# A change to a kernel

A Trainium2 kernel in raw Bass. Each change is traced through the code before it is run; then its result is given, and at the end why.

## The inputs

From the reference program:

~~~python
kernel_name = 'mk_decoder_postln_d1_seqx_r4_9ea57d'
~~~

The reference program's inputs, by name, type and shape:

~~~text
x: float32 [8, 256, 512]
ctx_2048: float32 [8, 256, 512]
mask_BxS2_ik0: int32 [8, 256]
L0_attn_W_Q: float32 [16, 512, 128]
L0_attn_W_K: float32 [16, 512, 128]
L0_attn_W_V: float32 [16, 512, 128]
L0_attn_W_O: float32 [16, 128, 512]
L0_attn_b_Q: float32 [16, 128]
L0_attn_b_K: float32 [16, 128]
L0_attn_b_V: float32 [16, 128]
L0_attn_b_O: float32 [512]
L0_xattn_Wq: float32 [512, 512]
L0_xattn_bq: float32 [512]
L0_xattn_Wk: float32 [512, 512]
L0_xattn_bk: float32 [512]
L0_xattn_Wv: float32 [512, 512]
L0_xattn_bv: float32 [512]
L0_xattn_Wo: float32 [512, 512]
L0_xattn_bo: float32 [512]
L0_xattn_ln_gamma: float32 [512]
L0_xattn_ln_beta: float32 [512]
L0_xattn_residual_scale: float32 []
L0_ffn_w1: float32 [2048, 512]
L0_ffn_b1: float32 [2048]
L0_ffn_gamma: float32 [2048]
L0_ffn_beta: float32 [2048]
L0_ffn_w2: float32 [512, 2048]
L0_ffn_b2: float32 [512]
~~~

## The kernel

This version passes the check below. Parts that the changes do not touch are left out, as marked.

~~~python
from contextlib import ExitStack
import concourse.bass as bass
from concourse import mybir
F32 = mybir.dt.float32
F32R = mybir.dt.float32r
BF16 = mybir.dt.bfloat16
I32 = mybir.dt.int32
ALU = mybir.AluOpType
ACT = mybir.ActivationFunctionType
AX_X = mybir.AxisListType.X
P = 128
def decoder_layer(nc, T, out):
    B, S, D = T["x"].shape
    HEADS = T["w_self"].shape[0] * 2
    GROUPS = HEADS // 2
    TILES = B * S // P
    PAIRS = B // 2
    CH = D // P
# ... lines 19 to 23 left out
    XD = D // XH
    CROSS_SCALE = 1.0 / float(XD) ** 0.5
    F = T["w1"].shape[2]
    FCH = F // P
    LN_EPS = 1e-5
    ROUND = 1.5 * 2.0 ** 23
    ctx = ExitStack()
    with ctx:
        def sem(name):
            return ctx.enter_context(nc.semaphore(name))
        def keep(name, shape, dt=F32):
            return ctx.enter_context(nc.sbuf_tensor(name, shape, dt))
        acc = keep("acc", [P, TILES, D])
        ident = keep("ident", [P, P])
# ... lines 38 to 43 left out
        psum = ctx.enter_context(nc.psum_tensor("psum", [P, 8 * 512], F32))
        bank = [psum[:, i * 512:(i + 1) * 512] for i in range(8)]
        xmax = keep("xmax", [P, TILES])
        recips = keep("recips", [P, TILES, 6], BF16)
        bias_rows = keep("bias_rows", [6, F], BF16)
# ... lines 49 to 90 left out
def self_attention(nc, T, env, keep):
    (acc, ident, bank, const_in, acc_in, o_added, UNITS, CH, D, W, S, LW, PAIRS, GROUPS, TILES,
     SELF_SCALE) = (env[n] for n in (
         "acc ident bank const_in acc_in o_added UNITS CH D W S LW PAIRS GROUPS TILES SELF_SCALE").split())
    F, recips, bias_rows = (env[n] for n in "F recips bias_rows".split())
# ... lines 96 to 100 left out
    psQ, psK, psV, psO, psS0, psS1, psT, psZ = bank
    psS = (psS0, psS1)
    with ExitStack() as ctx:
        def sem(name):
            return keep.enter_context(nc.semaphore(name))
        def sb(name, shape, dt=F32):
            return ctx.enter_context(nc.sbuf_tensor(name, shape, dt))
# ... lines 108 to 132 left out
        xT_in = [sem(f"xT_in{i}") for i in range(PAIRS)]
# ... lines 134 to 164 left out
        b1 = sb("b1", [P, 3, F // P])
        b1_parts = sb("b1_parts", [P, 3, F // P], BF16)
        def live(t, lag):
            return not isinstance(t, int) or 0 <= t - lag < UNITS
# ... lines 169 to 184 left out
        def o_bank(m):
            return psQ if isinstance(m, int) and m >= 2 * UNITS - 8 and m % 2 == 1 else psO
        def o_live(t, k):
            return live(t, 4) if k % 2 == 0 else live(t, 5)
        def sync(sp):
            xT = T["xT"]
            stages = [(stage[:, n % STG, :], T["w_self"][0, n], stage_in[n % STG]) for n in range(PIECES)]
            windows = [(acc[:, 4 * w:4 * w + 4, :], xT[:, :, w * W:(w + 1) * W], xT_in[w]) for w in range(PAIRS)]
            consts = [(dst[:], src, const_in) for dst, src in (
                (qk_bias, T["qk_bias"]), (cos, T["cos"]), (sin, T["sin"]), (tri, T["tri"]),
                (ident, T["ident"]), (v_bias, T["v_bias"].partition_broadcast(P)))]
# ... lines 196 to 205 left out
            pieces = nc.dram_tensor("b1_pieces", [3, F], BF16, kind="Internal").ap()
# ... lines 207 to 211 left out
            sp.dma_start(acc[:], T["x"].rearrange("b (j p) d -> p (b j) d", p=P)).then_inc(acc_in, 16)
# ... lines 213 to 216 left out
        def tensor(pe):
            def three(ps, pairs):
                last = None
                for n, (ah, al, bh, bl) in enumerate(pairs):
                    pe.matmul(ps, ah, bh, start=n == 0, stop=False)
                    pe.matmul(ps, ah, bl, start=False, stop=False)
                    last = pe.matmul(ps, al, bh, start=False, stop=n == len(pairs) - 1)
                return last
# ... lines 225 to 236 left out
            def project_v(t, k):
# ... lines 238 to 241 left out
                for j in range(2):
# ... lines 243 to 245 left out
                    last = three(psV[:, j * 256:(j + 1) * 256],
                                 [(x_hi[:, c, tok], x_lo[:, c, tok], wv[c][0], wv[c][1]) for c in range(CH)])
                last.then_inc(v_proj, 1)
# ... lines 249 to 257 left out
            def turn(u, b):
# ... lines 259 to 262 left out
                for n in range(3):
                    last = pe.transpose(psT[:, n * P:(n + 1) * P], p[:, b, n * P:(n + 1) * P], ident[:])
                last.then_inc(turned, 1)
            def mix(u, k, b):
# ... lines 267 to 274 left out
                last = pe.matmul(psZ[:, o + P:o + S], v[:, w % 2, 2 * b + 1, h * P:(h + 1) * P],
                                 pT[:, b, S:LW], start=False, stop=True)
                if b == 1:
                    last.then_inc(z_mm, 1)
# ... lines 279 to 320 left out
        def vector(dve):
            def split_x(w):
                for c in range(CH):
                    dve.wait_ge(x_rounded, w * CH + c + 1)
                    tok = slice(w * W, (w + 1) * W)
                    nc.vector.tensor_tensor(x_lo[:, c, tok], acc[:, w * CH + c, :], x_hi[:, c, tok].bitcast(F32),
                                            ALU.subtract).then_inc(x_split, 1)
            def split_bias():
# ... lines 329 to 331 left out
                nc.vector.tensor_tensor(b1[:, 1, :], b1[:, 0, :], b1_parts[:, 0, :], ALU.subtract).then_inc(b1_split, 1)
# ... lines 333 to 335 left out
                nc.vector.tensor_tensor(b1[:, 2, :], b1[:, 1, :], b1_parts[:, 1, :], ALU.subtract).then_inc(b1_split, 1)
# ... lines 337 to 341 left out
            def mask_and_max(u, b):
                dve.wait_ge(scores, u * 2 + b + 1)
                wait(dve, abs_ready, (u - 1) * 2 + b + 1)
                nc.vector.scalar_tensor_tensor(s[:, b, :], psS[b][:, 0:LW], SELF_SCALE, tri[:],
                                               ALU.mult, ALU.mult).then_inc(s_ready, 1)
# ... lines 347 to 352 left out
            def rope(t, k, which, g2):
# ... lines 354 to 356 left out
                bias = qk_bias[:, which, g2]
                for o, i, tab, dst in ((slice(0, P), slice(0, P), cos, rope_a),
# ... lines 359 to 361 left out
                    last = nc.vector.scalar_tensor_tensor(
                        dst[o, which, :].rearrange("p (b s) -> p b s", b=2),
                        ps[i, :].rearrange("p (b s) -> p b s", b=2), bias[i],
                        tab[i, :].unsqueeze(1).broadcast_to([n, 2, S]), ALU.add, ALU.mult)
                last.then_inc(qk_turned, 1)
            def times_sign(u, b):
                dve.wait_ge(e_ready, u * 2 + b + 1)
                wait(dve, turned, (u - 1) * 2 + b + 1)
                nc.vector.tensor_tensor(p[:, b, :], e[:, b, :], sgn[:, b, :], ALU.mult).then_inc(p_ready, 1)
            def invert(u, b):
                dve.wait_ge(total_ready, u * 2 + b + 1)
                nc.vector.tensor_scalar(total_e[:, b, :], total[:, b, :], 1e-6, None, ALU.add
# ... lines 374 to 377 left out
            def v_out(u, k, vb):
# ... lines 379 to 381 left out
                nc.vector.tensor_tensor(v[:, w % 2, 2 * h:2 * h + 2, :],
                                        psV[:, :].rearrange("p (j n) -> p j n", j=2),
                                        vb.unsqueeze(1).broadcast_to([P, 2, 256]), ALU.add
                                        ).then_inc(v_ready, 1)
            def z_low(u, k):
# ... lines 387 to 390 left out
                nc.vector.tensor_tensor(z_lo[:, w % 2, h, :], psZ[:, :], z_hi[:, w % 2, h, :].bitcast(F32),
                                        ALU.subtract).then_inc(z_ready, 1)
            def add_output(t, k, j):
# ... lines 394 to 398 left out
                tile = acc[:, 4 * w + first + j, :]
                nc.vector.tensor_tensor(tile, o_bank(n + j)[:, :], tile, ALU.add).then_inc(o_added, 1)
# ... lines 401 to 430 left out
        def scalar(act):
            def round_x(w):
                act.wait_ge(xT_in[w], 16)
                for c in range(CH):
                    nc.scalar.copy(x_hi[:, c, w * W:(w + 1) * W], acc[:, w * CH + c, :]).then_inc(x_rounded, 1)
# ... lines 436 to 441 left out
            def exps(u, b):
                act.wait_ge(max_ready, u * 2 + b + 1)
                act.wait_ge(abs_ready, u * 2 + b + 1)
                nc.scalar.activation(e[:, b, 0:P], e[:, b, 0:P], ACT.Exp, bias=neg_max[:, b, 0:1])
                nc.scalar.activation(e[:, b, P:LW], e[:, b, P:LW], ACT.Exp, bias=neg_max[:, b, 1:2]
# ... lines 447 to 453 left out
            def take_turned(u, b):
                act.wait_ge(turned, u * 2 + b + 1)
                wait(act, z_mm, u)
                nc.scalar.copy(pT[:, b, :], psT[:, 0:LW]).then_inc(pT_ready, 1)
# ... lines 458 to 482 left out
            round_x(0)
            for n in range(STG):
                round_piece(0, n)
            round_x(1)
            for n in range(STG, PIECES):
                round_piece(0, n)
            def emit(t, k, i):
# ... lines 490 to 506 left out
                if isinstance(t, int) and t + 2 < PAIRS:
                    round_x(t + 2)
            slots(act, emit)
        def gpsimd(pool):
            def split_low(n, g_done):
                pool.wait_ge(w_rounded, g_done + (n + 1))
                nc.gpsimd.tensor_tensor(w_lo[:, n, :], stage[:, n % STG, :], w_hi[:, n, :].bitcast(F32),
                                        ALU.subtract).then_inc(w_ready, 1)
            def add_rope(t, k, which):
                pool.wait_ge(qk_turned, t * 2 + which + 1)
                wait(pool, scores, (t - 2) * 2 + 2)
                nc.gpsimd.tensor_tensor(qk[:, k % 2, which, :], rope_a[:, which, :], rope_b[:, which, :],
                                        ALU.add).then_inc(qk_ready, 1)
            def norm(u, b):
                pool.wait_ge(inv_ready, u * 2 + b + 1)
                for rows, cols in ((0, slice(0, P)), (1, slice(P, LW))):
                    n = cols.stop - cols.start
                    last = nc.gpsimd.tensor_tensor(p[:, b, cols], p[:, b, cols],
                                                   inv[:, b, rows:rows + 1].broadcast_to([P, n]), ALU.mult)
                last.then_inc(p_normed, 1)
# ... lines 527 to 536 left out
            def emit(t, k, i):
# ... lines 538 to 546 left out
                elif live(t, 0):
# ... lines 548 to 556 left out
def cross_attention(nc, T, env, keep):
    (acc, ident, bank, o_added, x2_ready, B, CH, D, S, TILES, CROSS_SCALE, LN_EPS, UNITS) = (env[n] for n in (
        "acc ident bank o_added x2_ready B CH D S TILES CROSS_SCALE LN_EPS UNITS").split())
# ... lines 560 to 563 left out
    H = P // HEADS_IN
    ATTEND_DONE = TILES * 8
    psS, psA, psP, psO = bank[0:4], bank[4], (bank[5], bank[6]), bank[7]
    LIMIT = 50.0
    v_proj = env["shared_sems"]["v_proj"]
    with ExitStack() as ctx:
        def sem(name):
            return keep.enter_context(nc.semaphore(name))
        def sb(name, shape, dt=F32):
            return ctx.enter_context(nc.sbuf_tensor(name, shape, dt))
# ... lines 574 to 577 left out
        x1 = sb("x1", [P, 2, D])
# ... lines 579 to 582 left out
        b_o = sb("b_o", [P, D])
        vb = sb("vb", [P, D])
        ob = sb("ob", [P, D])
# ... lines 586 to 589 left out
        y = sb("y", [P, 2, D])
        qT = sb("qT", [P, 2, CH, S])
        kT = sb("kT", [P, 2, CH, S])
        v = sb("xv", [P, 2, 2, D])
# ... lines 594 to 600 left out
        gamma = sb("gamma", [P, D])
        beta = sb("beta", [P, D])
# ... lines 603 to 667 left out
        def live(b, back=0):
            return not isinstance(b, int) or 0 <= b - back < B
# ... lines 670 to 693 left out
        def tensor(pe):
            def three(ps, pairs):
                for n, (ah, al, bh, bl) in enumerate(pairs):
                    pe.matmul(ps, ah, bh, start=n == 0, stop=False)
                    pe.matmul(ps, ah, bl, start=False, stop=False)
                    last = pe.matmul(ps, al, bh, start=False, stop=n == len(pairs) - 1)
                return last
# ... lines 701 to 703 left out
            def project_k(b, o):
# ... lines 705 to 710 left out
                elif o == 1:
                    wait(pe, kq_out, b * 8)
                elif o == 2:
# ... lines 714 to 725 left out
            def turn_x(b, j):
                pe.wait_ge(x1_ready, b * 2 + j + 1)
                if j == 0:
                    pe.wait_ge(kq_out, b * 8 + 4)
                else:
                    pe.wait_ge(v_out, b * 2 + 2)
                for c in range(CH):
                    last = pe.transpose(psP[j][:, c * P:(c + 1) * P],
                                        x1[:, j, c * P:(c + 1) * P], ident[:])
                last.then_inc(t_mm, 1)
            def project_q(b, o):
# ... lines 737 to 740 left out
                elif o >= 2:
# ... lines 742 to 747 left out
            def score(b, par, c):
# ... lines 749 to 752 left out
                for kt in range(2):
                    for h in range(HEADS_IN):
                        rows = slice(h * H, (h + 1) * H)
                        last = pe.matmul(psS[h][:, kt * S:(kt + 1) * S], kT[rows, par, c, kt * P:(kt + 1) * P],
                                         qT[rows, par, c, :], start=True, stop=True)
                last.then_inc(s_mm, 1)
            def mix(b, par, c):
# ... lines 760 to 769 left out
                for h in range(HEADS_IN):
                    last = pe.matmul(psA[h * H:(h + 1) * H, S:2 * S], ones[:], e_sum[:, h, :], start=True, stop=True,
                                     tile_position=(0, h * H))
                last.then_inc(av_mm, 1)
            def output(b, par, j):
# ... lines 775 to 784 left out
                three((psP[1] if final else psO)[:, :], [(o_hi[:, par, c, tok], o_lo[:, par, c, tok], w_hi[:, O_ + c, :], w_lo[:, O_ + c, :])
                                  for c in range(CH)]).then_inc(o_mm, 1)
            def emit(b, par):
                for i in range(CH):
                    if live(b):
                        score(b, par, i)
                    if i == 2 and live(b + 1):
                        turn_x(b + 1, 0)
                        turn_x(b + 1, 1)
# ... lines 794 to 805 left out
        def vector(dve):
# ... lines 807 to 813 left out
            nc.vector.tensor_scalar(mask[:, :, 1], mask[:, :, 0], -1.0, LIMIT, ALU.add, ALU.mult).then_inc(consts, 1)
            nc.vector.tensor_tensor(rs2[:], rs[:], rs[:], ALU.mult).then_inc(consts, 1)
            nc.vector.tensor_scalar(q_bias_s[:], q_bias[:], CROSS_SCALE, None, ALU.mult).then_inc(consts, 1)
# ... lines 817 to 823 left out
            def norm(b, c):
# ... lines 825 to 830 left out
                nc.vector.scalar_tensor_tensor(o32[:, c % 2, :], psA[:, 0:S], 1.0 / (1.0 + 1e-8), inv[:],
                                               ALU.mult, ALU.mult).then_inc(normed, 1)
            def take_v(b, par, j):
                dve.wait_ge(v_mm, b * 2 + j + 1)
                nc.vector.tensor_tensor(v[:, par, j, :], psP[j][:, :], vb[:], ALU.add).then_inc(v_out, 1)
            def take_x(b, j):
                dve.wait_ge(t_rounded, b * 2 + j + 1)
                tok = slice(j * P, (j + 1) * P)
                nc.vector.tensor_tensor(x_lo[:, :, tok], psP[j][:, :].rearrange("p (c t) -> p c t", c=CH),
                                        x_hi[:, :, tok].bitcast(F32), ALU.subtract).then_inc(t_out, 1)
# ... lines 841 to 848 left out
            def guard_variance(n, b):
                dve.wait_ge(aggr_done[n], b * 2 + 2)
                wait(dve, rooted[n], b)
                if n == 1:
                    nc.vector.tensor_scalar(guard[:, n, :], mv[:, n, :, 1], rs2[:], LN_EPS, ALU.mult, ALU.add
                                            ).then_inc(guarded[n], 1)
                else:
                    nc.vector.tensor_scalar(guard[:, n, :], mv[:, n, :, 1], LN_EPS, None, ALU.add
                                            ).then_inc(guarded[n], 1)
            def x1_statistics(b):
                for j in range(2):
                    dve.wait_ge(biased, b * 2 + j + 1)
                    statistics(0, b, j, acc[:, tile_at(b, j), :], (x1_ready, b * 2))
                guard_variance(0, b)
            def x1_norm(b):
                dve.wait_ge(rooted[0], b + 1)
                wait(dve, x1_kept, b * 2)
                for j in range(2):
                    nc.vector.tensor_scalar(x1[:, j, :], acc[:, tile_at(b, j), :], mv[:, 0, j, 0:1],
                                            rstd[:, 0, j:j + 1], ALU.subtract, ALU.mult).then_inc(x1_ready, 1)
            def take_y(b, par, j):
                dve.wait_ge(o_mm, b * 2 + j + 1)
                wait(dve, summed, b * 2)
                ps = psP[1] if isinstance(b, int) and (b, j) == (B - 1, 1) else psO
                nc.vector.tensor_tensor(y[:, j, :], ps[:, :], ob[:], ALU.add).then_inc(y_out, 1)
# ... lines 874 to 877 left out
            def scale_y(b, par):
                dve.wait_ge(rooted[1], b + 1)
                wait(dve, z_done, b * 2)
                nc.vector.tensor_scalar(rstd_s[:], rstd[:, 1, :], rs[:], None, ALU.mult).then_inc(scaled, 1)
                dve.wait_ge(scaled, b + 1)
                for j in range(2):
                    nc.vector.tensor_scalar(y[:, j, :], y[:, j, :], mv[:, 1, j, 0:1], rstd_s[:, j:j + 1],
                                            ALU.subtract, ALU.mult).then_inc(z_done, 1)
            def finish_last():
                tile, res = y[:, 1, :], acc[:, TILES - 1, :]
                dve.wait_ge(z_done, TILES)
                nc.vector.tensor_tensor(tile, tile, gamma[:], ALU.mult).then_inc(last_step, 1)
                dve.wait_ge(x1_kept, TILES)
                dve.wait_ge(last_step, 1)
                nc.vector.tensor_tensor(tile, tile, beta[:], ALU.add).then_inc(last_step, 1)
                dve.wait_ge(last_step, 2)
                nc.vector.tensor_tensor(res, res, tile, ALU.add).then_inc(last_step, 1)
# ... lines 895 to 897 left out
                statistics(2, B - 1, 0, acc[:, TILES - 2, :], (x2_ready, (B - 1) * 2), TILES - 1)
                guard_variance(2, B - 1)
            def sum_statistics(b):
                for j in range(2):
                    dve.wait_ge(summed, b * 2 + j + 1)
                    statistics(2, b, j, acc[:, tile_at(b, j), :], (x2_ready, b * 2))
                guard_variance(2, b)
            def x2_norm(b):
                dve.wait_ge(rooted[2], b + 1)
                for j in range(2):
                    nc.vector.tensor_scalar(acc[:, tile_at(b, j), :], acc[:, tile_at(b, j), :], mv[:, 2, j, 0:1],
                                            rstd[:, 2, j:j + 1], ALU.subtract, ALU.mult).then_inc(x2_ready, 1)
            def x2_max(b):
                for j in range(2):
                    dve.wait_ge(x2_ready, b * 2 + j + 1)
                    nc.vector.tensor_reduce(xmax[:, bass.ds(b * 2 + j, 1)], acc[:, tile_at(b, j), :], AX_X, ALU.max,
                                            apply_absolute_value=True).then_inc(x_maxed, 1)
            def emit(b, par):
                for i in range(CH):
                    if live(b):
                        clip(b, i)
                    if i == 2 and live(b + 1):
                        take_x(b + 1, 0)
                        take_x(b + 1, 1)
# ... lines 922 to 925 left out
                    if isinstance(b, int) and b == -1 and i == 2:
                        for n in range(O_, PIECES):
                            dve.wait_ge(w_rounded, n + 1)
                            nc.vector.tensor_tensor(w_lo[:, n, :], stage[:, n % STG, :],
                                                    w_hi[:, n, :].bitcast(F32), ALU.subtract).then_inc(wo_ready, 1)
# ... lines 931 to 945 left out
                    if i == 2:
# ... lines 947 to 950 left out
                        elif live(b, 2):
# ... lines 952 to 956 left out
        def scalar(act):
# ... lines 958 to 971 left out
            def take_k(b, par, o):
                act.wait_ge(kq_mm, b * 8 + o + 1)
                nc.scalar.activation(kT[:, par, o, :], psP[(0, 1, 1, 0)[o]][:, 0:S], ACT.Identity,
                                     bias=k_bias[:, o:o + 1]).then_inc(kq_out, 1)
            def take_q(b, par, o):
                act.wait_ge(kq_mm, b * 8 + 4 + o + 1)
                nc.scalar.activation(qT[:, par, o, :], psP[o % 2][:, 0:S], ACT.Identity, scale=CROSS_SCALE,
                                     bias=q_bias_s[:, o:o + 1]).then_inc(kq_out, 1)
            def round_x(b, j):
                act.wait_ge(t_mm, b * 2 + j + 1)
                tok = slice(j * P, (j + 1) * P)
                nc.scalar.copy(x_hi[:, :, tok], psP[j][:, :].rearrange("p (c t) -> p c t", c=CH)
                               ).then_inc(t_rounded, 1)
            def keep_x(b, j):
                act.wait_ge(x1_ready, b * 2 + j + 1)
                nc.scalar.copy(acc[:, tile_at(b, j), :], x1[:, j, :]).then_inc(x1_kept, 1)
            def exps(b, par, c, heads):
# ... lines 989 to 991 left out
                for h in heads:
                    act.wait_ge(clipped, n * HEADS_IN + h + 1)
                    for kt in range(2):
                        part = e[:, c % 2, h, kt * S:(kt + 1) * S]
                        last = nc.scalar.activation(part, part, ACT.Exp, scale=mask_now[:, par, kt, 0:1],
                                                    bias=mask_now[:, par, kt, 1:2])
                    last.then_inc(e_ready, 1)
# ... lines 999 to 1001 left out
            def emit(b, par):
                for i in range(CH):
# ... lines 1004 to 1006 left out
                    if i == 2 and live(nb):
                        round_x(nb, 0)
                        round_x(nb, 1)
# ... lines 1010 to 1018 left out
                    if live(nb):
                        if i < 2:
                            take_k(nb, npar, 2 * i + 1)
                        elif i == 2:
# ... lines 1023 to 1037 left out
        def gpsimd(pool):
            def split_low(n):
                pool.wait_ge(w_rounded, n + 1)
                nc.gpsimd.tensor_tensor(w_lo[:, n, :], stage[:, n % STG, :], w_hi[:, n, :].bitcast(F32),
                                        ALU.subtract).then_inc(w_ready, 1)
            def split_c(b):
                pool.wait_ge(c_rounded, b + 1)
                nc.gpsimd.tensor_tensor(c_lo[:], c_raw[:], c_hi[:].bitcast(F32), ALU.subtract).then_inc(c_ready, 1)
            def split_o(b, par, c):
                pool.wait_ge(o_rounded, b * CH + c + 1)
                nc.gpsimd.tensor_tensor(o_lo[:, par, c, :], o32[:, c % 2, :], o_hi[:, par, c, :].bitcast(F32),
                                        ALU.subtract).then_inc(o_ready, 1)
            def sum_e(b, c):
                pool.wait_ge(e_ready, (b * CH + c + 1) * HEADS_IN)
                wait(pool, av_mm, b * CH + c)
                nc.gpsimd.tensor_tensor(e_sum[:], e[:, c % 2, :, 0:S], e[:, c % 2, :, S:2 * S], ALU.add
                                        ).then_inc(e_summed, 1)
            def add_bias(b):
                for j in range(2):
                    tile = acc[:, tile_at(b, j), :]
                    nc.gpsimd.tensor_tensor(tile, tile, b_o[:], ALU.add).then_inc(biased, 1)
# ... lines 1059 to 1062 left out
            def finish_y(b, par):
                for j in range(1 if isinstance(b, int) and b == B - 1 else 2):
# ... lines 1065 to 1068 left out
                    nc.gpsimd.tensor_tensor(tile, tile, gamma[:], ALU.mult).then_inc(gammaed, 1)
                    pool.wait_ge(gammaed, b * 2 + j + 1)
                    nc.gpsimd.tensor_tensor(tile, tile, beta[:], ALU.add).then_inc(betaed, 1)
                    pool.wait_ge(x1_kept, b * 2 + j + 1)
                    pool.wait_ge(betaed, b * 2 + j + 1)
                    nc.gpsimd.tensor_tensor(acc[:, tile_at(b, j), :], acc[:, tile_at(b, j), :], tile, ALU.add
# ... lines 1075 to 1100 left out
                        if live(b, 1):
                            root(1, b - 1, (scaled, b - 1))
                    if i == 3:
                        if live(b + 2):
                            if not (isinstance(b, int) and b + 2 == 0):
                                split_c(b + 2)
            bodies(pool, emit)
        return {"sync": sync, "tensor": tensor, "vector": vector, "scalar": scalar, "gpsimd": gpsimd}
def feed_forward(nc, T, out, env, keep):
    (acc, ident, bank, psum, x2_ready, out_done, B, CH, D, F, FCH, TILES, LN_EPS, ROUND, ones, w_part, w_sum, w_mean,
     w_inv, rnd, xmax, recips, bias_rows) = (env[n] for n in (
         "acc ident bank psum x2_ready out_done B CH D F FCH TILES LN_EPS ROUND ones w_part w_sum w_mean w_inv rnd "
         "xmax recips bias_rows").split())
# ... lines 1114 to 1120 stand in the diff
            return keep.enter_context(nc.semaphore(name))
        def sb(name, shape, dt=F32):
            return ctx.enter_context(nc.sbuf_tensor(name, shape, dt))
        raw1 = sb("raw1", [P, 3, QUARTER])
        spare = sb("fspare", [P, F])
        raw2 = sb("raw2", [P, 3, QUARTER])
        gamma = sb("gamma1", [P, F])
        raw_last = sb("raw_last", [P, 2, QUARTER])
        w_raw = [[raw1[:, 0, :], raw1[:, 1, :], raw1[:, 2, :], raw_last[:, 0, :]],
                 [raw2[:, 0, :], raw2[:, 1, :], raw2[:, 2, :], raw_last[:, 1, :]]]
        w1 = sb("w1", [P, CH, F], BF16)
        w2 = sb("w2", [P, FCH, D], BF16)
        beta = sb("beta1", [P, F])
# ... lines 1134 to 1141 stand in the diff
        yb = sb("yb", [P, 2, D])
        m_half = sb("fm_half", [P, 1])
        nrnd = sb("nrnd", [P, 1])
        xg = sb("xg", [P, TILES])
        xsc = sb("xsc", [P, TILES])
        xd = sb("xd", [P, TILES])
        xr = sb("xr", [P, 3, TILES])
        gsum = sb("gsum", [P, 2, 2])
        nm = sb("nm", [P, 2])
        ss = sb("ss", [P, 2])
        ve = sb("ve", [P, 2])
        rstd = sb("frstd", [P, 2])
        hmax = sb("hmax", [P, 2])
        hg = sb("hg", [P, 2])
        hs = sb("hs", [P, 2])
        hd = sb("hd", [P, TILES])
        ystats = sb("ystats", [P, 2, 6])
        ymv = sb("ymv", [P, 2, 2])
        yv = sb("yv", [P, 2])
# ... lines 1161 to 1169 stand in the diff
        small_in = {n: sem(n + "_in") for n in ("gamma1", "beta1", "b2")}
        out_done2 = [out_done, sem("out_done1")]
        def live(t):
            return 0 <= t < TILES
        def load_weights(sp):
            sems = env["shared_sems"]
            sp.wait_ge(sems["kq_mm"], B * 8)
            sp.wait_ge(sems["c_ready"], B)
            sp.wait_ge(sems["x1_kept"], TILES)
            sp.wait_ge(sems["xw_ready"], 12)
            sp.wait_ge(sems["wo_ready"], CH)
            for n, name in enumerate(("w1", "w2")):
                whole = T[name].rearrange("p a b -> p (a b)")
                for c in range(4):
                    sp.dma_start(w_raw[n][c], whole[:, c * QUARTER:(c + 1) * QUARTER]).then_inc(w_in[n][c], 16)
            sp.wait_ge(sems["xo_mm"], TILES)
            sp.dma_start(gamma[:], T["gamma1"].partition_broadcast(P)).then_inc(small_in["gamma1"], 16)
        def sync(sp):
# ... lines 1188 to 1196 stand in the diff
            if n == 0:
                pe.wait_ge(env["shared_sems"]["kq_out"], B * 8)
            pe.wait_ge(s["w_folded"], n + 1)
            pe.matmul(psW[n][:, 0:1], ones[:], w_sum[:, n:n + 1], start=True, stop=True).then_inc(s["w_meant"], 1)
        def tensor(pe):
            def turn_recips(j):
                ps = psH[j].bitcast(BF16)
# ... lines 1204 to 1220 stand in the diff
                    pe.wait_ge(s["rT_ready"], 4)
                    pe.wait_ge(env["shared_sems"]["rows_in"], 3 * 16)
                if f % 2 == 0 and t > 0:
                    pe.wait_ge(s["gelu_ready"], (t - 1) * 2 + f // 2 + 1)
                cols = slice(f * 512, (f + 1) * 512)
# ... lines 1226 to 1269 stand in the diff
            dve.wait_ge(w_in[n][c], 16)
            nc.vector.tensor_reduce(w_part[:, n, c:c + 1], w_raw[n][c], AX_X, ALU.add, apply_absolute_value=True
                                    ).then_inc(s["w_totals"], 1)
        def fold(dve, n):
            dve.wait_ge(s[("w_totals", "w2_totals")[n]], 4)
            nc.vector.tensor_reduce(w_sum[:, n:n + 1], w_part[:, n, :], AX_X, ALU.add).then_inc(s["w_folded"], 1)
        def weight_scale(dve, n):
            col = slice(n, n + 1)
            dve.wait_ge(s["w_meant"], n + 1)
            nc.vector.tensor_scalar(w_mean[:, col], psW[n][:, 0:1], 1.0 / (D * F), EPS, ALU.mult, ALU.max
                                    ).then_inc(s["w_meaned"], 1)
            dve.wait_ge(s["w_meaned"], n + 1)
            nc.vector.reciprocal(w_inv[:, col], w_mean[:, col]).then_inc(s["w_inverted"], 1)
        def cut_weight(dve, n, c):
            flat = (w1, w2)[n][:].rearrange("p a b -> p (a b)")
            dve.wait_ge(s["w_shifted"], n * 4 + c + 1)
            nc.vector.tensor_scalar(flat[:, c * QUARTER:(c + 1) * QUARTER], w_raw[n][c], ROUND, 1.0,
                                    ALU.subtract, ALU.min).then_inc(s["w_cut"], 1)
        def floor_weight(dve, n):
            flat = (w1, w2)[n][:].rearrange("p a b -> p (a b)")
# ... lines 1290 to 1296 left out
        def shift_weight(act, n):
            act.wait_ge(s["w_inverted"], n + 1)
            for c in range(4):
                nc.scalar.activation(w_raw[n][c], w_raw[n][c], ACT.Identity, scale=w_inv[:, n:n + 1], bias=rnd[:]
                                     ).then_inc(s["w_shifted"], 1)
        def vector_ahead(dve, b, i):
            if (b, i) == (B - 1, 1):
                nc.vector.memset(ones[:], 1.0)
                nc.vector.memset(rnd[:], ROUND)
                abs_sum(dve, 0, 0)
                abs_sum(dve, 0, 1)
            elif (b, i) == (B - 1, 2):
                abs_sum(dve, 0, 2)
            elif (b, i) == (B, 1):
                abs_sum(dve, 0, 3)
                fold(dve, 0)
            elif (b, i) == (B, 2):
                fold(dve, 1)
            elif (b, i) == (B, 3):
                weight_scale(dve, 0)
                weight_scale(dve, 1)
            elif (b, i) == (B + 1, 1):
                cut_weight(dve, 0, 0)
                cut_weight(dve, 0, 1)
            elif (b, i) == (B + 1, 3):
# ... lines 1322 to 1324 left out
        def tensor_ahead(pe, b, i):
            if (b, i) == (B, 2):
                total_weight(pe, 0)
            elif (b, i) == (B, 3):
                total_weight(pe, 1)
        def scalar_ahead(act, b, i):
# ... lines 1331 to 1333 left out
            elif (b, i) == (B, 0):
                abs_sum_2(act, 2)
                abs_sum_2(act, 3)
            elif (b, i) == (B, 3):
# ... lines 1338 to 1340 left out
        def vector(dve):
            dve.wait_ge(x2_ready, TILES)
            nc.vector.memset(m_half[:], -0.5)
            nc.vector.memset(nrnd[:], -ROUND)
            nc.vector.tensor_copy(ident_b[:], ident[:]).then_inc(s["fconsts"], 1)
            dve.wait_ge(env["x_maxed"], TILES)
            nc.vector.tensor_scalar(xg[:], xmax[:], EPS, 1.0 / QMAX, ALU.max, ALU.mult).then_inc(s["x_guarded"], 1)
            dve.wait_ge(s["x_guarded"], 1)
            nc.vector.reciprocal(xsc[:], xg[:]).then_inc(s["x_scaled"], 1)
            nc.vector.tensor_scalar(xd[:], xg[:], w_mean[:, 0:1], None, ALU.mult).then_inc(s["x_guarded"], 1)
            dve.wait_ge(s["x_guarded"], 2)
            nc.vector.reciprocal(xr[:, 0, :], xd[:]).then_inc(s["r_set"], 1)
            dve.wait_ge(s["r_set"], 1)
            nc.vector.tensor_copy(recips[:, :, 0:3], xr[:, 0, :].unsqueeze(2).broadcast_to([P, TILES, 3])
                                  ).then_inc(s["r_split"], 1)
            dve.wait_ge(s["r_split"], 1)
            nc.vector.tensor_tensor(xr[:, 1, :], xr[:, 0, :], recips[:, :, 0], ALU.subtract).then_inc(s["r_set"], 1)
            dve.wait_ge(s["r_set"], 2)
            nc.vector.tensor_copy(recips[:, :, 3:5], xr[:, 1, :].unsqueeze(2).broadcast_to([P, TILES, 2])
                                  ).then_inc(s["r_split"], 1)
            dve.wait_ge(s["r_split"], 2)
            nc.vector.tensor_tensor(xr[:, 2, :], xr[:, 1, :], recips[:, :, 3], ALU.subtract).then_inc(s["r_set"], 1)
            dve.wait_ge(s["r_set"], 3)
            nc.vector.tensor_copy(recips[:, :, 5], xr[:, 2, :]).then_inc(s["r_split"], 1)
            def mean(t):
                dve.wait_ge(s["gelu_ready"], t * 2 + 2)
                if t > 1:
                    dve.wait_ge(s["squared"], t - 1)
                p = t % 2
                nc.vector.tensor_scalar(nm[:, p:p + 1], gsum[:, p, 0:1], gsum[:, p, 1:2], -1.0 / F, ALU.add, ALU.mult
                                        ).then_inc(s["mean_ready"], 1)
            def scale_gamma(t):
                dve.wait_ge(s["mean_ready"], t + 1)
                if t == 0:
# ... lines 1375 to 1381 stand in the diff
            def norm_h(t):
                dve.wait_ge(s["rooted"], t + 1)
                dve.wait_ge(s["u_ready"], t + 1)
                if t == 0:
                    dve.wait_ge(small_in["beta1"], 16)
                p = t % 2
                nc.vector.scalar_tensor_tensor(hn[:, t % 3, :], hn[:, t % 3, :], rstd[:, p:p + 1], beta[:],
                                               ALU.mult, ALU.add).then_inc(s["hn_ready"], 1)
            def scale_h(t):
                p = t % 2
                dve.wait_ge(s["hn_ready"], t + 1)
                nc.vector.tensor_reduce(hmax[:, p:p + 1], hn[:, t % 3, :], AX_X, ALU.max, apply_absolute_value=True
                                        ).then_inc(s["h_maxed"], 1)
                dve.wait_ge(s["h_maxed"], t + 1)
                if t > 1:
                    dve.wait_ge(s["d2_ready"], t - 1)
                nc.vector.tensor_scalar(hg[:, p:p + 1], hmax[:, p:p + 1], EPS, 1.0 / QMAX, ALU.max, ALU.mult
                                        ).then_inc(s["h_guarded"], 1)
                dve.wait_ge(s["h_guarded"], t + 1)
                if t > 1:
                    dve.wait_ge(s["rounded"], t - 1)
                nc.vector.reciprocal(hs[:, p:p + 1], hg[:, p:p + 1]).then_inc(s["h_scaled"], 1)
            def take_y(t):
                p = t % 2
                dve.wait_ge(s["f2"], t + 1)
                dve.wait_ge(s["d2_ready"], t + 1)
# ... lines 1408 to 1414 stand in the diff
                dve.wait_ge(s["y_stat"], t + 1)
# ... lines 1416 to 1436 stand in the diff
        def scalar(act):
            act.wait_ge(x2_ready, TILES)
            def sign_weight(c):
                flat = w2[:].rearrange("p a b -> p (a b)")
                act.wait_ge(s["w_shifted"], 4 + c + 1)
                nc.scalar.activation(flat[:, c * QUARTER:(c + 1) * QUARTER], w_raw[1][c], ACT.Sign, bias=nrnd[:]
                                     ).then_inc(s["w2_quantised"], 1)
            def take_recips(j):
                act.wait_ge(s["r_turned"], j + 1)
                nc.scalar.copy(rT[:, 4 * j:4 * j + 4, :].rearrange("p t n -> p (t n)"), psH[j].bitcast(BF16)[0:6, 0:4 * P]
                               ).then_inc(s["rT_ready"], 1)
            def gelu(t, half):
                act.wait_ge(s["f1"], t * 4 + half * 2 + 2)
# ... lines 1450 to 1452 left out
                nc.scalar.activation(h[:, p, half * 1024:(half + 1) * 1024], psum[:, half * 1024:(half + 1) * 1024],
                                     ACT.Gelu, scale=xd[:, t:t + 1], accum_out=gsum[:, p, half:half + 1]
                                     ).then_inc(s["gelu_ready"], 1)
            def square(t):
                p = t % 2
                act.wait_ge(s["mean_ready"], t + 1)
                if t > 1:
                    act.wait_ge(s["vared"], t - 1)
                nc.scalar.activation(spare[:], h[:, p, :], ACT.Square, bias=nm[:, p:p + 1], accum_out=ss[:, p:p + 1]
                                     ).then_inc(s["squared"], 1)
            def round_h(t):
                p = t % 2
# ... lines 1465 to 1507 stand in the diff
                    pool.wait_ge(small_in["b2"], 16)
                nc.gpsimd.tensor_tensor(acc[:, t, :], acc[:, t, :], b2[:], ALU.add).then_inc(s["acc_biased"], 1)
            def root_h(t):
                p = t % 2
                pool.wait_ge(s["squared"], t + 1)
                nc.gpsimd.tensor_scalar(ve[:, p:p + 1], ss[:, p:p + 1], 1.0 / F, LN_EPS, ALU.mult, ALU.add
                                        ).then_inc(s["vared"], 1)
                pool.wait_ge(s["vared"], t + 1)
                if t > 1:
                    pool.wait_ge(s["hn_ready"], t - 1)
                nc.gpsimd.tensor_tensor(rstd[:, p:p + 1], ve[:, p:p + 1], m_half[:], ALU.pow).then_inc(s["rooted"], 1)
            def scale_out(t):
                p = t % 2
                pool.wait_ge(s["h_guarded"], t + 1)
                nc.gpsimd.tensor_tensor(hd[:, t:t + 1], hg[:, p:p + 1], w_mean[:, 1:2], ALU.mult
                                        ).then_inc(s["d2_ready"], 1)
            def norm_y(t):
                p = t % 2
                pool.wait_ge(s["y_aggr"], t + 1)
                nc.gpsimd.tensor_scalar(yv[:, p:p + 1], ymv[:, p, 1:2], LN_EPS, 1.0, ALU.add, ALU.mult
                                        ).then_inc(s["y_guarded"], 1)
                pool.wait_ge(s["y_guarded"], t + 1)
                nc.gpsimd.tensor_tensor(yr[:, p:p + 1], yv[:, p:p + 1], m_half[:], ALU.pow).then_inc(s["y_rooted"], 1)
                pool.wait_ge(s["y_rooted"], t + 1)
                nc.gpsimd.tensor_scalar(ym[:, p:p + 1], ymv[:, p, 0:1], -1.0, yr[:, p:p + 1], ALU.mult, ALU.mult
                                        ).then_inc(s["y_centred"], 1)
# ... lines 1534 to 1545 stand in the diff
                if live(t - 1):
                    scale_out(t - 1)
                if live(t - 3):
                    norm_y(t - 3)
        return {"sync": sync, "tensor": tensor, "vector": vector, "scalar": scalar, "gpsimd": gpsimd}
def kernel(**inputs):
    import numpy as np
    import concourse.bacc as bacc
    from concourse.bass_utils import run_bass_kernel_spmd
    a = {k: np.asarray(v) for k, v in inputs.items()}
    x = a["x"]
    B, S, D = x.shape
    H, _, E = a["L0_attn_W_Q"].shape
    C = D // P
# ... lines 1560 to 1566 left out
    wo = a["L0_attn_W_O"].reshape(H // 2, 2, E, D)
    w_self = np.stack([wq[:, 0], wk[:, 0], wv[:, 0], wv[:, 1], wq[:, 1], wk[:, 1], wo[:, 0], wo[:, 1]], axis=1)
    def out_chunks(w):
        return w.reshape(C, P, C, P).transpose(0, 3, 2, 1).reshape(C, P, D)
    def in_chunks(w):
        return w.T.reshape(C, P, D)
# ... lines 1573 to 1578 left out
    arrays = {
        "x": x,
        "xT": x.reshape(B * S, C, P).transpose(2, 1, 0),
# ... lines 1582 to 1587 left out
        "ident": np.eye(P, dtype=np.float32),
        "w1": a["L0_ffn_w1"].T.reshape(C, P, -1).transpose(1, 0, 2),
        "w2": a["L0_ffn_w2"].T.reshape(-1, P, D).transpose(1, 0, 2),
# ... lines 1591 to 1602 left out
    for name, value in arrays.items():
        value = np.ascontiguousarray(value)
        feeds[name + "_dram"] = value
        T[name] = nc.dram_tensor(name + "_dram", value.shape, mybir.dt.from_np(value.dtype), kind="ExternalInput").ap()
    out = nc.dram_tensor("out_dram", (B, S, D), F32, kind="ExternalOutput").ap()
# ... lines 1608 to 1611 left out
~~~

## The check

Each version is built for the chip and then run in the instruction-level simulator with its race detector on. The run must end, and the outputs must be finite and agree with the reference within bounds. A version can fail by a data race, a semaphore race, a deadlock, NaN or inf, wrong values, a read of memory that it has not written, or a refusal by the build. The simulator fills memory that was never written with NaN and refuses most reads of bytes that still belong to an earlier tile. The race detector takes semaphore waits and drains, with what follows from them, as order. Queue order serves between TensorE's matmuls and transposes, except in the row-tile case below; on another engine it does not order a compute instruction's write after an earlier compute instruction's read, whatever the distance. It also counts as data races, when nothing orders them, two engines on one PSUM bank and 32-partition quadrant, reads included; two matmuls from different row tiles of one tiling mode into one bank and quadrant; and two Pool instructions in which different Q7 cores both read or both write the same 16 partitions, the cores being counted from each operand's start partition. A wait on an engine's compute instruction covers its earlier compute instructions. Most reads of SBUF or PSUM bytes last written under another tensor's name are refused, padding included.

## Change 1, to the kernel above

~~~diff
--- before.py
+++ after.py
@@ -1114,7 +1114,7 @@
     QUARTER = D * F // P // 4
     QMAX = 127.0
     EPS = 1e-5
-    psH, psT, psO = bank[0:4], bank[4:7], bank[7]
+    psH, psO = bank[0:4], (bank[7], bank[6])
     psW = (bank[5], bank[0])
     with ExitStack() as ctx:
         def sem(name):
@@ -1134,8 +1134,10 @@
         b2 = sb("b2", [P, D])
         h = sb("h", [P, 2, F])
         hn = raw1
+        hq = sb("hq", [P, 2, F], BF16)
         hT = sb("hT", [P, 2, FCH, P], BF16)
         xs = sb("xs", [P, 2, D])
+        xq = sb("xq", [P, 2, D], BF16)
         xT = sb("xT", [P, 3, CH, P], BF16)
         rT = sb("rT", [6, TILES, P], BF16)
         ident_b = sb("ident_b", [P, P], BF16)
@@ -1161,9 +1163,9 @@
         yr = sb("yr", [P, 2])
         ym = sb("ym", [P, 2])
         names = ("w_totals w2_totals w_folded w_meant w_meaned w_inverted w_shifted w_cut w_quantised w2_quantised "
-                 "fconsts x_guarded x_scaled r_set r_split r_turned rT_ready xs_ready x_turned xT_ready f1 "
+                 "fconsts x_guarded x_scaled r_set r_split r_turned rT_ready xs_ready xq_ready xT_ready f1 "
                  "gelu_ready mean_ready u_ready squared vared rooted hn_ready h_maxed h_guarded h_scaled d2_ready "
-                 "rounded h_turned hT_ready f2 acc_biased y_ready y_stat y_aggr y_guarded y_rooted y_centred "
+                 "rounded hq_ready hT_ready f2 acc_biased y_ready y_stat y_aggr y_guarded y_rooted y_centred "
                  "y_normed").split()
         s = {n: sem("f_" + n) for n in names}
         w_in = [[sem(f"w{n + 1}_in{c}") for c in range(4)] for n in range(2)]
@@ -1188,9 +1190,28 @@
             sp.wait_ge(x2_ready, TILES)
             for dst, src in ((beta, "beta1"), (b2, "b2")):
                 sp.dma_start(dst[:], T[src].partition_broadcast(P)).then_inc(small_in[src], 16)
-            for t in range(TILES):
+            def turn_x(t):
+                sp.wait_ge(s["xq_ready"], t + 1)
+                if t > 2:
+                    sp.wait_ge(s["f1"], (t - 2) * 4)
+                sp.dma_start(xT[:, t % 3, :, :], xq[:, t % 2, :], transpose=True).then_inc(s["xT_ready"], 16)
+            def turn_h(t):
+                sp.wait_ge(s["hq_ready"], t + 1)
+                if t > 1:
+                    sp.wait_ge(s["f2"], t - 1)
+                sp.dma_start(hT[:, t % 2, :, :], hq[:, t % 2, :], transpose=True).then_inc(s["hT_ready"], 16)
+            def put_y(t):
                 sp.wait_ge(s["y_normed"], t + 1)
                 sp.dma_start(T["out"][t], yb[:, t % 2, :]).then_inc(out_done2[t % 2], 16)
+            turn_x(0)
+            turn_x(1)
+            for t in range(TILES + 5):
+                if live(t + 2):
+                    turn_x(t + 2)
+                if live(t - 2):
+                    turn_h(t - 2)
+                if live(t - 4):
+                    put_y(t - 4)
             for done in out_done2:
                 sp.wait_ge(done, TILES // 2 * 16)
         def total_weight(pe, n):
@@ -1204,17 +1225,9 @@
                 for i in range(4):
                     last = pe.transpose(ps[0:6, i * P:(i + 1) * P], recips[:, 4 * j + i, :], ident_b[:])
                 last.then_inc(s["r_turned"], 1)
-            def turn_x(t):
-                pe.wait_ge(s["xs_ready"], t + 1)
-                n = 5 * (t - 2) + 4
-                if live(t - 5):
-                    pe.wait_ge(s["hT_ready"], (t - 5) * 4 + 2)
-                for c in range(CH):
-                    last = pe.transpose(psT[n % 3][:, c * P:(c + 1) * P], xs[:, t % 2, c * P:(c + 1) * P], ident[:])
-                last.then_inc(s["x_turned"], 1)
             def up(t, f):
                 if f == 0:
-                    pe.wait_ge(s["xT_ready"], t + 1)
+                    pe.wait_ge(s["xT_ready"], (t + 1) * 16)
                     if t == 0:
                         pe.wait_ge(s["w_quantised"], 1)
                 if t == 0:
@@ -1226,44 +1239,23 @@
                 for c in range(CH):
                     pe.matmul(psH[f], xT[:, t % 3, c, :], w1[:, c, cols], start=c == 0, stop=False)
                 pe.matmul(psH[f], rT[:, t, :], bias_rows[:, cols], start=False, stop=True).then_inc(s["f1"], 1)
-            def turn_h(t, g):
-                if g == 0:
-                    pe.wait_ge(s["rounded"], t + 1)
-                if g == 0 and t > 0:
-                    pe.wait_ge(s["hT_ready"], (t - 1) * 4 + 3)
-                elif g == 1 and t > 0:
-                    pe.wait_ge(s["hT_ready"], (t - 1) * 4 + 4)
-                elif g == 2:
-                    pe.wait_ge(s["xT_ready"], min(t + 4, TILES - 1) + 1)
-                elif g == 3:
-                    pe.wait_ge(s["hT_ready"], t * 4 + 1)
-                n = 5 * (t + 3) + g
-                for c in range(4):
-                    k = 4 * g + c
-                    last = pe.transpose(psT[n % 3][:, c * P:(c + 1) * P], hn[:, t % 3, k * P:(k + 1) * P], ident[:])
-                last.then_inc(s["h_turned"], 1)
             def down(t):
                 if t == 0:
                     pe.wait_ge(s["w2_quantised"], 4)
-                if t > 0:
-                    pe.wait_ge(s["y_ready"], t)
+                if t > 1:
+                    pe.wait_ge(s["y_ready"], t - 1)
+                pe.wait_ge(s["hT_ready"], (t + 1) * 16)
                 for k in range(FCH):
-                    if k % 4 == 0:
-                        pe.wait_ge(s["hT_ready"], t * 4 + k // 4 + 1)
-                    last = pe.matmul(psO, hT[:, t % 2, k, :], w2[:, k, :], start=k == 0, stop=k == FCH - 1)
+                    last = pe.matmul(psO[t % 2], hT[:, t % 2, k, :], w2[:, k, :], start=k == 0, stop=k == FCH - 1)
                 last.then_inc(s["f2"], 1)
             pe.wait_ge(s["fconsts"], 1)
             pe.wait_ge(s["r_split"], 3)
             for j in range(4):
                 turn_recips(j)
-            for t in range(-2, TILES + 3):
+            for t in range(TILES + 3):
                 for f in range(4):
                     if live(t):
                         up(t, f)
-                    if live(t - 3):
-                        turn_h(t - 3, f)
-                if live(t + 2):
-                    turn_x(t + 2)
                 if live(t - 3):
                     down(t - 3)
         def abs_sum(dve, n, c):
@@ -1375,7 +1367,7 @@
                     dve.wait_ge(small_in["gamma1"], 16)
                     dve.wait_ge(s["w_quantised"], 1)
                 if t > 2:
-                    dve.wait_ge(s["h_turned"], (t - 3) * 4 + 4)
+                    dve.wait_ge(s["hq_ready"], t - 2)
                 p = t % 2
                 nc.vector.scalar_tensor_tensor(hn[:, t % 3, :], h[:, p, :], nm[:, p:p + 1], gamma[:], ALU.add, ALU.mult
                                                ).then_inc(s["u_ready"], 1)
@@ -1408,7 +1400,7 @@
                 dve.wait_ge(s["acc_biased"], t + 1)
                 if t > 1:
                     dve.wait_ge(out_done2[p], t // 2 * 16)
-                nc.vector.scalar_tensor_tensor(yb[:, p, :], psO, hd[:, t:t + 1], acc[:, t, :], ALU.mult, ALU.add
+                nc.vector.scalar_tensor_tensor(yb[:, p, :], psO[p], hd[:, t:t + 1], acc[:, t, :], ALU.mult, ALU.add
                                                ).then_inc(s["y_ready"], 1)
                 dve.wait_ge(s["y_ready"], t + 1)
                 nc.vector.bn_stats(ystats[:, p, :], yb[:, p, :]).then_inc(s["y_stat"], 1)
@@ -1416,21 +1408,12 @@
                 if t > 1:
                     dve.wait_ge(s["y_centred"], t - 1)
                 nc.vector.bn_aggr(ymv[:, p, :], ystats[:, p, :]).then_inc(s["y_aggr"], 1)
-            def take_x(t):
-                dve.wait_ge(s["x_turned"], t + 1)
-                if t > 2:
-                    dve.wait_ge(s["f1"], (t - 2) * 4)
-                n = 5 * (t - 2) + 4
-                nc.vector.tensor_scalar(xT[:, t % 3, :, :].rearrange("p c n -> p (c n)"), psT[n % 3], ROUND, QMAX,
-                                        ALU.subtract, ALU.min).then_inc(s["xT_ready"], 1)
-            for t in range(-2, TILES + 3):
+            for t in range(TILES + 3):
                 if live(t):
                     mean(t)
                     scale_gamma(t)
                 if live(t - 3):
                     take_y(t - 3)
-                if live(t + 2):
-                    take_x(t + 2)
                 if live(t):
                     norm_h(t)
                     scale_h(t)
@@ -1465,43 +1448,38 @@
                 act.wait_ge(s["h_scaled"], t + 1)
                 nc.scalar.activation(hn[:, t % 3, :], hn[:, t % 3, :], ACT.Identity, scale=hs[:, p:p + 1], bias=rnd[:]
                                      ).then_inc(s["rounded"], 1)
-            def take_h(t, g):
-                act.wait_ge(s["h_turned"], t * 4 + g + 1)
-                if t > 1 and g == 0:
-                    act.wait_ge(s["f2"], t - 1)
-                n = 5 * (t + 3) + g
-                nc.scalar.activation(hT[:, t % 2, 4 * g:4 * g + 4, :].rearrange("p c n -> p (c n)"), psT[n % 3],
-                                     ACT.Identity, bias=nrnd[:]).then_inc(s["hT_ready"], 1)
+            def cut_h(t):
+                act.wait_ge(s["rounded"], t + 1)
+                if t > 1:
+                    act.wait_ge(s["hT_ready"], (t - 1) * 16)
+                nc.scalar.activation(hq[:, t % 2, :], hn[:, t % 3, :], ACT.Identity, bias=nrnd[:]
+                                     ).then_inc(s["hq_ready"], 1)
             act.wait_ge(s["fconsts"], 1)
             for j in range(4):
                 take_recips(j)
             for c in range(4):
                 sign_weight(c)
-            for t in range(0, TILES + 3):
-                if live(t - 3):
-                    take_h(t - 3, 0)
+            for t in range(TILES + 1):
                 if live(t):
                     gelu(t, 0)
-                if live(t - 3):
-                    take_h(t - 3, 1)
-                    take_h(t - 3, 2)
-                if live(t):
                     gelu(t, 1)
-                if live(t - 3):
-                    take_h(t - 3, 3)
-                if live(t):
                     square(t)
                 if live(t - 1):
                     round_h(t - 1)
+                    cut_h(t - 1)
         def gpsimd(pool):
             pool.wait_ge(s["fconsts"], 1)
             def round_x(t):
                 if t == 0:
                     pool.wait_ge(s["x_scaled"], 1)
-                if t > 1:
-                    pool.wait_ge(s["x_turned"], t - 1)
                 nc.gpsimd.tensor_scalar(xs[:, t % 2, :], acc[:, t, :], xsc[:, t:t + 1], ROUND, ALU.mult, ALU.add
                                         ).then_inc(s["xs_ready"], 1)
+            def cut_x(t):
+                pool.wait_ge(s["xs_ready"], t + 1)
+                if t > 1:
+                    pool.wait_ge(s["xT_ready"], (t - 1) * 16)
+                nc.gpsimd.tensor_scalar(xq[:, t % 2, :], xs[:, t % 2, :], 1.0, -ROUND, ALU.mult, ALU.add
+                                        ).then_inc(s["xq_ready"], 1)
             def bias_acc(t):
                 pool.wait_ge(s["xs_ready"], t + 1)
                 if t == 0:
@@ -1534,12 +1512,13 @@
                 pool.wait_ge(s["y_centred"], t + 1)
                 nc.gpsimd.tensor_scalar(yb[:, p, :], yb[:, p, :], yr[:, p:p + 1], ym[:, p:p + 1], ALU.mult, ALU.add
                                         ).then_inc(s["y_normed"], 1)
-            round_x(0)
-            round_x(1)
-            round_x(2)
+            for t in range(3):
+                round_x(t)
+                cut_x(t)
             for t in range(0, TILES + 3):
                 if live(t + 3):
                     round_x(t + 3)
+                    cut_x(t + 3)
                 if live(t):
                     bias_acc(t)
                     root_h(t)
~~~

### Trace

1. The hunks, in order.
- Constants: `psT` (banks 4 to 6) goes. `psO` becomes `(bank[7], bank[6])`.
- Buffers: adds `hq` [P, 2, F] BF16 and `xq` [P, 2, D] BF16. None is removed.
- Names: `x_turned` becomes `xq_ready`, and `h_turned` becomes `hq_ready`.
- `sync`: adds `turn_x`, `turn_h` and `put_y`. `turn_x` and `turn_h` use `transpose=True` DMAs into `xT` and `hT`, with +16 on `xT_ready` and `hT_ready`.
- `tensor`: the PE transposes `turn_x` and `turn_h` go. `up` waits `(t + 1) * 16`, and `down` alternates banks.
- `vector`: `take_x` goes, `scale_gamma` waits `hq_ready`, and `take_y` reads `psO[p]`.
- `scalar`: `take_h` becomes `cut_h`.
- `gpsimd`: `cut_x` is added, and `round_x` loses its wait.

2. PSUM. `down(t)` writes `psO[t % 2]` after `y_ready >= t - 1`, which is `take_y(t-2)`, the last reader of that bank. At t=2 it needs `y_ready >= 1`, so `take_y(0)` has read bank 7. At t=3 bank 6 follows `take_y(1)`. `take_y(t)` waits `f2 >= t + 1` and reads `psO[p]` with p = t % 2. Cross attention's use of banks 6 and 7 lies before `x2_ready`. The PE passes `fconsts`, which the DVE raises after `x2_ready >= TILES`. The banks are sound.

3. `xs` reuse without the old wait. `round_x(2)` overwrites slot 0, which `cut_x(0)` read. Is that read ordered first? The queue is `round_x(0), cut_x(0), round_x(1), cut_x(1), round_x(2)`. `cut_x(1)` waits `xs_ready >= 2`, set by `round_x(1)`, and that wait covers the earlier `cut_x(0)`. Later trips repeat this, so `pool.wait_ge(s["xs_ready"], t + 1)` closes it.

4. Values. `xs` holds integer + ROUND. `xs * 1.0 - ROUND` gives an integer of magnitude at most 127, exact in bf16. The lost `QMAX` minimum has nothing to cut, because `xsc` divides by max/127 and rounding leaves 127. `cut_h` subtracts ROUND by `bias=nrnd`, as `take_h` did.

5. `hn` and `hq`. `scale_gamma(t)` overwrites `hn[t % 3]` after `hq_ready >= t - 2`, so `cut_h(t-3)` has read it. `cut_h(t)` waits `rounded >= t + 1`. It rewrites `hq[t % 2]` after `hT_ready >= (t - 1) * 16`, meant as the end of `turn_h(t-2)`.

6. Deadlock. SP trip t=2 issues `turn_x(4)` (`f1 >= 8`) and `turn_h(0)`. `f1 >= 8` needs `up(1)`, hence `turn_x(1)`, issued before the loop. At t=4, `put_y(0)` needs `norm_y(0)` from the Pool's t=3. That needs `take_y(0)` and `down(0)`, and `hT` from SP t=2. Pool t=3 runs `cut_x(6)`, which needs `turn_x(4)` from SP t=2. `put_y(TILES-1)` comes at trip TILES+3, inside `range(TILES + 5)`. No cycle shows.

7. DMA completion. SP issues `turn_x(0)` after `xq_ready >= 1` and `turn_x(1)` after `xq_ready >= 2`. Nothing makes SP wait for the first transfer. Both add to `xT_ready`, and `up(0)` waits for 16. `cut_x(2)` likewise waits for 16 before rewriting `xq[0]`. The Trainium skill's DMA page states that completion is not FIFO per issuing engine, and that two DMAs in flight on one semaphore can fill each other's count. So 16 can be reached with increments of `turn_x(1)` while `turn_x(0)` has not landed. A middle trip repeats it: `turn_x(5)` waits `f1 >= 12`, which says nothing of `turn_x(4)`. The old code gave each output slot its own semaphore, `out_done2[t % 2]`. This is a real semaphore race if the kernel builds. `hT_ready` has the same shape.

8. Legality of the transposes. SP is an HWDGE queue, the dtype is two bytes, the partition count is 128 and the destination is SBUF. All transposes sit on one stream, which the corruption warning permits. The Trainium skill does not say whether a `[P, CH, P]` destination is accepted by the builder.

9. Space. The new buffers add 10240 bytes per partition, so does the block still fit? Sizes: the four 512-column `up` pieces and two 1024-column `gelu` halves give F = 2048. The four-by-four `turn_recips` gives TILES = 16. D = 512 and QUARTER = 2048.
- `raw1` 24576, `fspare` 8192, `raw2` 24576, `gamma1` 8192, `raw_last` 16384: 81920.
- `w1` 16384, `w2` 16384, `beta1` 8192, `b2` 2048: 124928.
- `h` 16384, `hq` 8192, `hT` 8192: 157696.
- `xs` 4096, `xq` 2048, `xT` 3072, `rT` 4096 (six rows still reserve their bytes on all partitions): 171008.
- `ident_b` 256, `yb` 4096: 175360.
- Small statistics, `m_half` to `ym`: 616, giving 175976.
- Kept: `acc` 32768, `ident` 512, `bias_rows` 4096, `xmax` 64, `recips` 192: 37632, giving 213608.

10. The limit. The Trainium skill's SBUF page gives 224 KiB active less 16 KiB of descriptor scratch, about 208 KiB or 212992 bytes. The printed allocations pass it by 616 bytes, before `ones`, `w_part`, `w_sum`, `w_mean`, `w_inv`, `rnd` and any padding. Before the change the same list was 203368 and fitted. The lines that make `nc` are left out, so a smaller scratch cannot be excluded. With the stated carveout the last `sb` calls find no room.

11. Weighing. Banks, `xs`, values and queue progress close. Two faults remain. The space overrun is met first, when the kernel is built, and does not depend on any schedule. The shared `xT_ready` count over two transposes in flight is next, and would be reported as a semaphore race if the tensors did fit. The forecast is a refusal by the build for lack of SBUF, with the semaphore race as the alternative.

Verdict before the run: the build refuses it (chance of passing: 7 in 100).

### Result

The version failed with a semaphore race.

~~~text
SemaphoreRace: PE (I-3713) waits for semaphore $215 f_xT_ready >= 16, which can be met by SP (I-226) (incremented it to 16) and also by SP (I-228) (incremented it to 32): on hardware the wait may pass after either.
~~~

## Trying a fix

Step 7 found it. I-226 is `turn_x(0)` and I-228 `turn_x(1)`; both feed `f_xT_ready`, so the PE's wait for 16 in `up(0)` has two suppliers. Each transpose must follow its predecessor's full count; one SP wait supplies this without new semaphores, and `turn_h` needs its twin.

~~~diff
--- before.py
+++ after.py
@@ -1193,4 +1193,6 @@
             def turn_x(t):
                 sp.wait_ge(s["xq_ready"], t + 1)
+                if t > 0:
+                    sp.wait_ge(s["xT_ready"], t * 16)
                 if t > 2:
                     sp.wait_ge(s["f1"], (t - 2) * 4)
@@ -1198,4 +1200,6 @@
             def turn_h(t):
                 sp.wait_ge(s["hq_ready"], t + 1)
+                if t > 0:
+                    sp.wait_ge(s["hT_ready"], t * 16)
                 if t > 1:
                     sp.wait_ge(s["f2"], t - 1)
~~~

Increment t + 1 of either semaphore now follows the full count of the first t, so every wait in `up`, `down`, `cut_x` and `cut_h` has one supplier. The added waits name transfers already issued, so they close no cycle, and no semaphore or buffer is added. The remaining risk is a fault hidden until now, chiefly the chunk layout that the transposing DMA gives `xT` and `hT`, which would show as wrong values. Chance of passing: 79 in 100.

The patched version passed the check.

The run confirms that the added order removes the reported race and that the transposed layout gives right values; it was not run on a chip. The `hT_ready` twin was not tested alone. The cause's "Each transpose must follow its predecessor's full count" is too strong: separate semaphores for transfers in flight would also do. The patch cures the race with more order than needed, giving up the overlap of successive `xT` transposes and of successive `hT` transposes.

## Why change 1 failed

The message names two increments that can meet one wait. The DMA page gives the rule behind it: completion is not FIFO per issuing engine, so two DMAs in flight on one semaphore can fill each other's count.

A chip could meet this fault: that DMA page reports stale reads seen in one test program on trn2 when two DMAs in flight share a semaphore.

The kernel before the change raised `xT_ready` from DVE instructions, one step per tile, so no DMA shared it.

The trace in hindsight. Step 7 found the reported fault, with its first-trip pair and its `hT_ready` twin. The forecast went wrong in steps 10 and 11. The listed bytes recount to 213608, which is 616 above 212992, but the limit was assumed: the SBUF page's 16 KiB scratch was taken as this kernel's reserve. Step 10 itself said that "a smaller scratch cannot be excluded", and step 11 still ranked the overrun first as independent of any schedule.

The first run got as far as a race report, and the patched version passed with `hq`, `xq` and every other listed buffer kept, so the build did not refuse the space. That result and the page's 208 KiB disagree if the list is right; the printed text does not show which reserve applies.

The race followed from printed lines alone, and should have ranked above a refusal resting on an unprinted limit.

To carry over. When a producer becomes a DMA, check for each wait whether a later DMA on the same semaphore can be issued before the earlier one is known complete. A race proved by printed lines outranks a narrow space overrun whose limit is not printed.
